# A change to a kernel

A Trainium2 kernel in raw Bass. Each change is traced through the code before it is run; then its result is given, and at the end why.

## The inputs

From the reference program:

~~~python
kernel_name = 'mk_gnn_resnorm_d2_gnn_r8_7e9587'
~~~

The reference program's inputs, by name, type and shape:

~~~text
x: float32 [12500, 96]
src: int32 [212500]
dst: int32 [212500]
edge_attr_96: float32 [212500, 96]
L0_gnn_W: float32 [96, 96]
L0_gnn_b: float32 [96]
L1_gnn_Wq: float32 [96, 96]
L1_gnn_bq: float32 [96]
L1_gnn_Wk: float32 [96, 96]
L1_gnn_bk: float32 [96]
L1_gnn_We: float32 [96, 96]
L1_gnn_be: float32 [96]
L1_gnn_Wv: float32 [96, 96]
L1_gnn_bv: float32 [96]
~~~

## The kernel

This version passes the check below. Parts that the changes do not touch are left out, as marked.

~~~python
from contextlib import ExitStack
import concourse.bass as bass
from concourse import mybir
from concourse.alu_op_type import AluOpType as ALU
FP32 = mybir.dt.float32
I32 = mybir.dt.int32
ACT = mybir.ActivationFunctionType
AX = mybir.AxisListType
DVE_ENGINE = mybir.EngineType.DVE
PE_ENGINE = mybir.EngineType.PE
POOL_ENGINE = mybir.EngineType.Pool
ACT_ENGINE = mybir.EngineType.Activation
SP_ENGINE = mybir.EngineType.SP
P = 128
NODES, EDGES, D, HEADS = 12500, 212500, 96, 8
HD = D // HEADS
NT = -(-NODES // P)
ET = -(-EDGES // P)
G = 4
NG = -(-ET // G)
TAIL_ROWS = -(-(EDGES - (ET - 1) * P) // 32) * 32
WIN = 64
CT = 4
CN = CT * P
NC = -(-NT // CT)
PER = -(-(CN * EDGES) // (NODES * G * P))
LAG = 4
# ... lines 28 to 40 stand in the diff
EPS_MSG, EPS_LN, EPS_Z, CLIP = 1e-7, 1e-5, 1e-6, 5.0
def tiles_of_group(g):
    return min(G, ET - g * G)
def tiles_of_chunk(c):
# ... lines 45 to 51 stand in the diff
            return ctx.enter_context(nc.sbuf_tensor(name, shape, dt))
        def ps(name, shape, dt=FP32):
            return ctx.enter_context(nc.psum_tensor(name, shape, dt))
        def sem(name):
            return ctx.enter_context(nc.semaphore(name))
        query = nc.dram_tensor("query", (NT * P + P, D), FP32, kind="Internal").ap()
        key_value = nc.dram_tensor("key_value", (NT * P, 2 * D), FP32, kind="Internal").ap()
        state0 = nc.dram_tensor("state0", (NT * P, 3 * D), FP32, kind="Internal").ap()
# ... lines 60 to 84 stand in the diff
        ys = sb("ys", [P, CT, D])
        outs = sb("outs", [P, 2, CT, D])
        bn = sb("bn", [P, CT, 6])
        mv = sb("mv", [P, CT, 2])
# ... lines 89 to 101 stand in the diff
        both = sb("both", [P, 2])
        lim = sb("lim", [P, 4])
        top1 = sb("top1", [1, 4])
        gneg = sb("gneg", [P, 1])
        flag = sb("flag", [1, 1], I32)
        xr = rows[:, :, :, :].rearrange("p a b c -> p (a b c)")[:, 0:R0 * G * D].rearrange(
            "p (a b c) -> p a b c", b=G, c=D)
        dst_i = qkv[:, :, :, :].rearrange("p a b c -> p (a b c)")[:, 0:NG * G].bitcast(I32)
        line = qkv[0:1, :, :, :].rearrange("p a b c -> p (a b c)")
# ... lines 111 to 118 stand in the diff
        ps_misc = banks[:, 7, :]
        ps_e = [banks[:, b, 0:G * D] for b in range(2)]
        ps_q = [banks[:, 2 + b, 0:G * D] for b in range(2)]
        ps_t = banks[:, 4, 0:2 * P]
        ps_sum1 = [banks[0:W1, 5 + b, 0:WIN] for b in range(2)]
        ps_z = banks[:, 7, 0:CT * W1].rearrange("p (a b) -> p a b", b=W1)
        s_src = [sem(f"s_src{b}") for b in range(2)]
        s_dst = sem("s_dst")
        s_x = [sem(f"s_x{b}") for b in range(XP)]
        s_w = sem("s_w")
        s_const = sem("s_const")
        s_init = sem("s_init")
        s_dve = sem("s_dve")
        s_both = sem("s_both")
# ... lines 133 to 137 left out
        s_wi = sem("s_wi")
        s_row = [sem(f"s_row{r}") for r in range(R0)]
        s_relu = sem("s_relu")
        s_exp = sem("s_exp")
        s_p = sem("s_p")
        s_oh = sem("s_oh")
        s_sum = sem("s_sum")
        s_add = sem("s_add")
        s_zero = sem("s_zero")
# ... lines 147 to 152 stand in the diff
        s_ve = sem("s_ve")
        s_var = sem("s_var")
        s_std = sem("s_std")
        s_norm = sem("s_norm")
# ... lines 157 to 165 left out
        s_oh1 = sem("s_oh1")
# ... lines 167 to 211 left out
        why = "first nodes of the groups are node numbers, and the ring's columns are below its length"
        def irregular(engine, kind):
            engine.wait_ge(s_flag, 1)
            return nc.values_load_multi_w_load_instructions(
                flag[0:1, 0:1], engines=[kind], min_val=0, max_val=1,
                skip_runtime_bounds_check_because="it is 0 or 1")[1][0]
        def group_values(kind, table, g, top):
            n = min(4, NG - g)
            return nc.values_load_multi_w_load_instructions(
                table[0:1, g:g + n], engines=[kind], min_val=0, max_val=top,
# ... lines 222 to 227 stand in the diff
            def store_tables(c):
                b, n = c % 2, tiles_of_chunk(c)
                sp.wait_ge(s_ev, c * CT + n)
                lo, hi = c * CN, c * CN + n * P
                sp.dma_start(query[lo:hi, :].rearrange("(k p) c -> p k c", p=P),
                             qkv[:, b, 0:n, 0:D]).then_inc(s_kvw[b], 16)
                sp.dma_start(key_value[lo:hi, :].rearrange("(k p) c -> p k c", p=P),
                             qkv[:, b, 0:n, D:3 * D]).then_inc(s_kvw[b], 16)
            def store_out(c):
                b, n = c % 2, tiles_of_chunk(c)
                sp.wait_ge(s_y2, c + 1)
                sp.dma_start(out[:, c * CT:c * CT + n, :], outs[:, b, 0:n, :]).then_inc(s_out[b], 16)
            def tables_written():
                for b in range(2):
                    sp.wait_ge(s_kvw[b], 32 * ((NC + 1 - b) // 2))
            sp.dma_start(src_i[:, 0:R0 * G], src_pt[:, 0:R0 * G]).then_inc(s_src[0], 16)
            sp.dma_start(dst_i[:, :], dst_pt).then_inc(s_dst, 16)
# ... lines 245 to 251 stand in the diff
            sp.wait_ge(s_init, 1)
            sp.dma_start(query[NT * P:NT * P + P, :], zeros[:, 0:D]).then_inc(s_pad, 16)
            def edge_by_edge(gathers, s_edge, s_loaded, s_done, s_stored, state, new_state, before_tile=None):
                with sp.Fori(0, NG) as g:
                    for k in range(G):
                        t = g * G + k
                        sp.dma_start(e_ids, ids[bass.ds(t, 1), :]).then_inc(s_edge, 16)
# ... lines 259 to 262 left out
                        with sp.Fori(0, P) as u:
                            src, dst = (nc.values_load_multi_w_load_instructions(
                                e_ids[0:1, bass.ds(u + lo, 1)], engines=[SP_ENGINE], min_val=0, max_val=NT * P - 1,
                                skip_runtime_bounds_check_because="ids are node numbers")[1][0] for lo in (0, P))
                            rows_of = {"src": src, "dst": dst, "edge": u}
                            for to, table, which in gathers:
                                sp.dma_start(to, table[bass.ds(rows_of[which], 1), :]).then_inc(s_loaded, 16)
                            sp.wait_ge(s_done, g * (G * P) + u + (k * P + 1))
                            sp.nop(nofuse=True)
                            sp.dma_start(state[bass.ds(dst, 1), :], new_state).then_inc(s_stored, 16)
                            sp.wait_ge(s_stored, g * (16 * G * P) + u * 16 + (k * 16 * P + 16))
                            sp.nop(nofuse=True)
            with sp.If(1 - irregular(sp, SP_ENGINE)):
# ... lines 276 to 281 left out
                def load_queries(g, node):
# ... lines 283 to 285 left out
                    for half in range(2):
                        sp.dma_start(qw[half * WIN:(half + 1) * WIN, r, half * D:(half + 1) * D],
                                     query[bass.ds(node, WIN), :]).then_inc(s_qw[r], 16)
# ... lines 289 to 294 left out
                for g in range(-QA, NG):
                    ahead_of = g + QA
                    if ahead_of < NG:
                        if ahead_of % 4 == 0:
                            nodes = group_values(SP_ENGINE, base, ahead_of, NT * P - 1)
# ... lines 300 to 302 left out
                    for c in range(NC):
                        if last_group(c) + 10 == g:
                            store_out(c)
                for c in range(NC):
                    if last_group(c) + 10 >= NG:
                        store_out(c)
                sp.nop(nofuse=True)
            with sp.If(irregular(sp, SP_ENGINE)):
                flat0 = state0.rearrange("(k p) c -> p k c", p=P)
                flat1 = state1.rearrange("(k p) c -> p k c", p=P)
                sp.dma_start(flat0, zeros[:, :].unsqueeze(1).to_broadcast([P, NT, 3 * D])).then_inc(s_prep, 16)
                sp.dma_start(flat1, zeros[:, 0:W1].unsqueeze(1).to_broadcast([P, NT, W1])).then_inc(s_prep, 16)
                sp.wait_ge(s_prep, 32)
# ... lines 316 to 329 stand in the diff
                    sp.dma_start(ea[0:D, 0, 0, :], edge_t[bass.ds(g, 1)].rearrange("a c n -> (a c) n")
                                 [:, k * P:(k + 1) * P]).then_inc(s_tin1, 16)
                    sp.wait_ge(s_pcp, g * G + (k + 1))
# ... lines 333 to 339 left out
                for c in range(NC):
                    lo, n = c * CN, tiles_of_chunk(c) * P
                    if c >= RINGC:
                        sp.wait_ge(s_zero1, c - RINGC + 2)
                    with nc.allow_non_contiguous_dma(reason="the ordered path turns its rows over"):
                        sp.dma_start(sums1[:, ring(c):ring(c) + n],
                                     state1[lo:lo + n, :].rearrange("n c -> c n")).then_inc(s_back1, 16)
                    store_out(c)
                sp.nop(nofuse=True)
            for b in range(2):
# ... lines 350 to 356 stand in the diff
                               base=0, pattern=[[-1, P]], channel_multiplier=1).then_inc(s_const, 1)
            pool.iota(done_to[:, :], pattern=[[CN, NG // PER + 2], [0, PER]], base=-CN,
                      channel_multiplier=0).then_inc(s_const, 1)
            def gather(g, r, to, table, s):
                for u in range(tiles_of_group(g)):
                    n = TAIL_ROWS if g * G + u == ET - 1 else P
                    pool.indirect_dma_start(
                        out=to[0:n, r, u, :], out_offset=None, in_=table,
                        in_offset=bass.IndirectOffsetOnAxis(ap=src_i[0:n, g * G + u:g * G + u + 1], axis=0)
# ... lines 366 to 370 left out
            with pool.If(1 - irregular(pool, POOL_ENGINE)):
# ... lines 372 to 374 left out
                for b in range(2):
                    pool.wait_ge(s_kvw[b], 32 * ((NC + 1 - b) // 2))
                for g in range(NG):
                    if g >= R1:
                        pool.wait_ge(s_vals, g - R1 + 1)
                    gather(g, g % R1, rows, key_value, s_row1[g % R1])
                pool.nop(nofuse=True)
        @block.tensor
        def _(pe):
            pe.wait_ge(s_const, 4)
            pe.wait_ge(s_both, 2)
            for j in range(2):
                last = nc.tensor.transpose(ps_misc[0:1, j * P:(j + 1) * P], both[:, j:j + 1], ident[:, :])
            last.then_inc(s_flat, 1)
            pe.wait_ge(s_top, 1)
# ... lines 390 to 408 stand in the diff
                if c:
                    pe.wait_ge(s_x1t, c)
                for u in range(tiles_of_chunk(c)):
                    last = nc.tensor.transpose(ps_xt[:, u * P:(u + 1) * P], x1[:, c * CT + u, :], ident[:, :])
                last.then_inc(s_xtr, 1)
            def project_nodes(c):
                pe.wait_ge(s_x1t, c + 1)
                for u in range(tiles_of_chunk(c)):
                    k = c * CT + u
# ... lines 418 to 421 left out
            def turn_sums(c, n_added):
                pe.wait_ge(s_add1, n_added)
                if c and c % RINGC == 0:
                    pe.wait_ge(s_fold1, c // RINGC)
                if c:
                    pe.wait_ge(s_quot, c)
                for u in range(tiles_of_chunk(c)):
                    lo = ring(c) + u * P
                    last = nc.tensor.transpose(ps_z[:, u, :], sums1[:, lo:lo + P], ident[0:W1, 0:W1])
# ... lines 431 to 461 stand in the diff
                pe.wait_ge(s_x1t, NC)
                pe.wait_ge(s_ev, NT)
                def edge_products(g):
# ... lines 465 to 468 left out
                    for u in range(tiles_of_group(g)):
                        last = nc.tensor.matmul(ps_e[b][:, u * D:(u + 1) * D], ea[:, r, u, :], we_sb[:, :],
                                                start=True, stop=True)
                    last.then_inc(s_ee, 1)
                def query_rows(g):
# ... lines 474 to 478 left out
                    for j in range(2):
                        last = nc.tensor.matmul(ps_q[b][:, 2 * j * D:2 * (j + 1) * D], onehot_t[:, b, j, :],
                                                qw[:, r, :], start=True, stop=True)
                    last.then_inc(s_qe, 1)
                def turn_onehot(g):
                    pe.wait_ge(s_oh1, g + 1)
                    if g:
                        pe.wait_ge(s_oht, g)
# ... lines 487 to 493 stand in the diff
                    pe.wait_ge(s_vals, g + 1)
# ... lines 495 to 501 stand in the diff
                edge_products(0)
                query_rows(0)
                turn_onehot(1)
                for g in range(NG + 1):
# ... lines 506 to 512 left out
                    for c in range(NC):
                        if last_group(c) + 3 == g:
                            turn_sums(c, last_group(c) + 1)
                for c in range(NC):
                    if last_group(c) + 3 > NG:
                        turn_sums(c, last_group(c) + 1)
# ... lines 519 to 524 stand in the diff
                with pe.Fori(0, NG * G) as t:
                    pe.wait_ge(s_tin1, t * 16 + 16)
                    nc.tensor.matmul(ps_e[0][:, 0:D], ea[:, 0, 0, :], we_sb[:, :], start=True,
                                     stop=True).then_inc(s_proj, 1)
                for c in range(NC):
                    pe.wait_ge(s_back1, 16 * (c + 1))
                    turn_sums(c, 0)
# ... lines 532 to 537 stand in the diff
                if c:
                    act.wait_ge(s_norm, c)
                nc.scalar.activation(std[:, 0:n], inv[:, 0:n], ACT.Sqrt).then_inc(s_std, 1)
            def copy_turned(c):
                n = tiles_of_chunk(c) * P
                act.wait_ge(s_xtr, c + 1)
                if c:
                    act.wait_ge(s_qkv, c * CT)
                nc.scalar.copy(x1t[0:D, 0:n], ps_xt[:, 0:n]).then_inc(s_x1t, 1)
            def copy_projected(c):
                if c >= 2:
                    act.wait_ge(s_kvw[c % 2], 32 * (c // 2))
                for u in range(tiles_of_chunk(c)):
                    k = c * CT + u
                    act.wait_ge(s_qkv, k + 1)
                    nc.scalar.copy(qkv[:, c % 2, u, :], ps_qkv[k % 2]).then_inc(s_ev, 1)
            def root1(c):
                n = tiles_of_chunk(c)
                act.wait_ge(s_var1, c + 1)
                nc.scalar.activation(std[:, 0:n], inv[:, 0:n], ACT.Sqrt).then_inc(s_std1, 1)
            with act.If(1 - irregular(act, ACT_ENGINE)):
                def relu_rows(g):
                    b, r, n = g % 2, g % R0, tiles_of_group(g)
                    act.wait_ge(s_row[r], 16 * G * (g // R0) + 16 * n)
                    if g >= 2:
                        act.wait_ge(s_p, g - 1)
                    nc.scalar.activation(relu[:, b, 0:n, :], xr[:, r, 0:n, :], ACT.Relu).then_inc(s_relu, 1)
                def exp_rows(g):
                    b, n = g % 2, tiles_of_group(g)
# ... lines 567 to 569 left out
                    nc.scalar.activation(ex[:, b, 0:n, 0:D], relu[:, b, 0:n, :], ACT.Exp,
                                         bias=gneg[:, :]).then_inc(s_exp, 1)
# ... lines 572 to 581 stand in the diff
                for g in range(NG):
                    if g + 1 < NG:
# ... lines 584 to 590 stand in the diff
                    if g >= 2:
                        act.wait_ge(s_qe, g - 1)
                    nc.scalar.copy(onehot_t[:, g % 2, :, :].rearrange("p a b -> p (a b)"), ps_t).then_inc(s_oht, 1)
                def exp_scores(g):
                    b, n = g % 2, tiles_of_group(g)
# ... lines 596 to 598 left out
                    nc.scalar.activation(vals[:, b, 0:n, D:W1], score[:, b, 0:n, :], ACT.Exp).then_inc(s_exp1, 1)
                copy_onehot(0)
                copy_onehot(1)
                for g in range(NG):
# ... lines 603 to 605 left out
                    for c in range(NC):
                        if last_group(c) + 6 == g:
                            root1(c)
                for c in range(NC):
                    if last_group(c) + 6 >= NG:
                        root1(c)
                act.nop(nofuse=True)
            with act.If(irregular(act, ACT_ENGINE)):
                with act.Fori(0, NG * G * P) as n:
# ... lines 615 to 620 stand in the diff
                with act.Fori(0, NG * G) as t:
                    act.wait_ge(s_proj, t + 1)
                    nc.scalar.copy(prod[:, 0, 0, :], ps_e[0][:, 0:D]).then_inc(s_pcp, 1)
# ... lines 624 to 626 left out
                for c in range(NC):
# ... lines 628 to 630 left out
        def _(dve):
            chain = [0]
            def link(ins):
                chain[0] += 1
                ins.then_inc(s_dve, 1)
                dve.wait_ge(s_dve, chain[0])
# ... lines 637 to 640 left out
            V.memset(mt[D:D + 1, :], 1.0)
            V.memset(x1t[D:D + 1, :], 1.0)
# ... lines 643 to 681 stand in the diff
            link(V.tensor_scalar(top1[:, 3:4], top1[:, 0:1], LIMIT, None, ALU.is_gt))
            V.tensor_tensor(flag[:, :], top1[:, 3:4], top1[:, 1:2], ALU.max).then_inc(s_flag, 1)
# ... lines 684 to 704 stand in the diff
                    last = V.bn_aggr(mv[:, u, :], bn[:, u, :])
                last.then_inc(s_ag, 1)
                dve.wait_ge(s_ag, c + 1)
                V.tensor_scalar(inv[:, 0:n], mv[:, 0:n, 1], EPS_LN, None, ALU.add).then_inc(s_ve, 1)
                dve.wait_ge(s_ve, c + 1)
                V.reciprocal(inv[:, 0:n], inv[:, 0:n]).then_inc(s_var, 1)
# ... lines 711 to 717 stand in the diff
                n = tiles_of_chunk(c)
                o = ring(c)
                dve.wait_ge(s_z, c + 1)
                V.memset(sums1[:, o:o + n * P], 0.0).then_inc(s_zero1, 1)
                V.tensor_scalar(zr[:, 0:n, :], ps_z[:, 0:n, D:W1], EPS_Z, None, ALU.add).then_inc(s_zr, 1)
                dve.wait_ge(s_zr, 2 * c + 1)
                V.reciprocal(zr[:, 0:n, :], zr[:, 0:n, :]).then_inc(s_zr, 1)
                dve.wait_ge(s_zr, 2 * c + 2)
                V.tensor_tensor(ys[:, 0:n, :].rearrange("p k (h d) -> p k h d", d=HD),
                                ps_z[:, 0:n, 0:D].rearrange("p k (h d) -> p k h d", d=HD),
                                zr[:, 0:n, :].unsqueeze(3).to_broadcast([P, n, HEADS, HD]), ALU.mult).then_inc(s_quot, 1)
                dve.wait_ge(s_quot, c + 1)
                V.tensor_tensor(ys[:, 0:n, :], ys[:, 0:n, :], x1[:, c * CT:c * CT + n, :], ALU.add).then_inc(s_res, 1)
            def out_stats(c):
                n = tiles_of_chunk(c)
                dve.wait_ge(s_res, c + 1)
                for u in range(n):
                    last = V.bn_stats(bn[:, u, :], ys[:, u, :])
                last.then_inc(s_bn1, 1)
                dve.wait_ge(s_bn1, c + 1)
                for u in range(n):
                    last = V.bn_aggr(mv[:, u, :], bn[:, u, :])
                last.then_inc(s_ag1, 1)
                dve.wait_ge(s_ag1, c + 1)
                V.tensor_scalar(inv[:, 0:n], mv[:, 0:n, 1], EPS_LN, None, ALU.add).then_inc(s_ve1, 1)
                dve.wait_ge(s_ve1, c + 1)
                V.reciprocal(inv[:, 0:n], inv[:, 0:n]).then_inc(s_var1, 1)
            def out_norm(c):
# ... lines 746 to 748 left out
                for u in range(tiles_of_chunk(c)):
                    last = V.tensor_scalar(outs[:, c % 2, u, :], ys[:, u, :], mv[:, u, 0:1], std[:, u:u + 1],
                                           ALU.subtract, ALU.mult)
                last.then_inc(s_y2, 1)
            with dve.If(1 - irregular(dve, DVE_ENGINE)):
                def weigh_rows(g):
                    b, n = g % 2, tiles_of_group(g)
# ... lines 756 to 799 stand in the diff
                    dve.wait_ge(s_row1[r], 16 * G * (g // R1) + 16 * n)
                    dve.wait_ge(s_qe, g + 1)
                    V.tensor_tensor(prod[:, b, 0:n, :], rows[:, r, 0:n, 0:D],
                                    ps_q[b][:, 0:n * D].rearrange("p (a b) -> p a b", b=D), ALU.mult).then_inc(s_pk, 1)
                def weigh_values(g):
                    b, r, n = g % 2, g % R1, tiles_of_group(g)
                    dve.wait_ge(s_exp1, g + 1)
                    V.tensor_tensor(vals[:, b, 0:n, 0:D].rearrange("p a (h d) -> p a h d", d=HD),
                                    rows[:, r, 0:n, D:2 * D].rearrange("p a (h d) -> p a h d", d=HD),
                                    vals[:, b, 0:n, D:W1].unsqueeze(3).to_broadcast([P, n, HEADS, HD]),
                                    ALU.mult).then_inc(s_vals, 1)
                def edge_scores(g):
                    b, n = g % 2, tiles_of_group(g)
                    dve.wait_ge(s_pk, g + 1)
                    V.tensor_tensor(prod[:, b, 0:n, :], prod[:, b, 0:n, :],
                                    ps_e[b][:, 0:n * D].rearrange("p (a b) -> p a b", b=D), ALU.mult).then_inc(s_pe, 1)
                def add_values(g, at):
# ... lines 817 to 821 left out
                    acc = sums1[:, bass.ds(at, WIN)]
                    V.tensor_tensor(acc, acc, ps_sum1[g % 2], ALU.add).then_inc(s_add1, 1)
                def head_sums(g):
                    b, n = g % 2, tiles_of_group(g)
                    dve.wait_ge(s_pe, g + 1)
                    V.tensor_reduce(score[:, b, 0:n, :], prod[:, b, 0:n, :].rearrange("p a (h d) -> p a h d", d=HD),
                                    AX.X, ALU.add).then_inc(s_red, 1)
                def clip_scores(g):
                    b, n = g % 2, tiles_of_group(g)
# ... lines 831 to 833 left out
                def fold_ring1(c):
                    dve.wait_ge(s_add1, last_group(c) + 1)
                    link(V.tensor_tensor(sums1[:, 0:WIN], sums1[:, 0:WIN], sums1[:, RN:SW], ALU.add))
                    V.memset(sums1[:, RN:SW], 0.0).then_inc(s_fold1, 1)
                def out_stages(at):
                    for c in range(NC):
                        if last_group(c) == at and c and c % RINGC == 0:
                            fold_ring1(c)
                        if last_group(c) + 2 == at:
                            quotients(c)
                        if last_group(c) + 3 == at:
                            out_stats(c)
# ... lines 846 to 853 stand in the diff
                    if 0 < g <= NG:
                        weigh_values(g - 1)
                    if g < NG:
                        edge_scores(g)
                    if g >= 2:
                        if (g - 2) % 4 == 0:
                            cols = group_values(DVE_ENGINE, slot, g - 2, RN - 1)
                        add_values(g - 2, cols[(g - 2) % 4])
# ... lines 862 to 868 stand in the diff
                        out_stages(g - 2)
                for at in range(NG, NG + 6):
                    out_stages(at)
                V.memset(lim[:, 0:1], 0.0)
            with dve.If(irregular(dve, DVE_ENGINE)):
                top, weight, weighted = (e_state[:, k * D:(k + 1) * D] for k in range(3))
                m = e_row[:, 0:D]
                with dve.Fori(0, NG * G * P) as n:
                    dve.wait_ge(s_load, n * 32 + 32)
                    V.tensor_scalar(m, m, 0.0, EPS_MSG, ALU.max, ALU.add).then_inc(s_one, 1)
# ... lines 879 to 886 left out
                    V.tensor_tensor(weight, weight, e_diff[:, 0:D], ALU.mult)
                    V.tensor_tensor(weighted, weighted, e_diff[:, 0:D], ALU.mult)
                    V.tensor_tensor(m, m, e_diff[:, D:2 * D], ALU.mult).then_inc(s_one, 1)
                    dve.wait_ge(s_one, n * 5 + 4)
                    V.tensor_tensor(weight, weight, e_diff[:, D:2 * D], ALU.add).then_inc(s_one, 1)
# ... lines 892 to 901 stand in the diff
                    dve.wait_ge(s_load1, n * 64 + 64)
                    V.tensor_tensor(e_query, e_query, e_row[:, 0:D], ALU.mult).then_inc(s_one1, 1)
                    dve.wait_ge(s_one1, n * 5 + 1)
                    V.tensor_tensor(e_query, e_query, e_proj, ALU.mult).then_inc(s_one1, 1)
                    dve.wait_ge(s_one1, n * 5 + 2)
                    V.tensor_reduce(e_score, e_query.rearrange("p (h d) -> p h d", d=HD), AX.X, ALU.add).then_inc(s_one1, 1)
# ... lines 908 to 910 left out
                    V.tensor_tensor(e_row[:, D:2 * D].rearrange("p (h d) -> p h d", d=HD),
                                    e_row[:, D:2 * D].rearrange("p (h d) -> p h d", d=HD),
                                    e_score.unsqueeze(2).to_broadcast([1, HEADS, HD]), ALU.mult).then_inc(s_one1, 1)
                    V.tensor_tensor(total, total, e_score, ALU.add).then_inc(s_one1, 1)
                    dve.wait_ge(s_one1, n * 5 + 5)
                    V.tensor_tensor(e_state[:, 0:D], e_state[:, 0:D], e_row[:, D:2 * D], ALU.add).then_inc(s_new1, 1)
                for c in range(NC):
                    if c and c % RINGC == 0:
                        V.memset(lim[:, 0:1], 0.0).then_inc(s_fold1, 1)
# ... lines 920 to 922 left out
                V.memset(lim[:, 0:1], 0.0)
def kernel(x, src, dst, edge_attr_96, L0_gnn_W, L0_gnn_b, L1_gnn_Wq, L1_gnn_bq, L1_gnn_Wk, L1_gnn_bk,
# ... lines 925 to 928 left out
    x, src, dst, edge, w0, b0, wq, bq, wk, bk, we, be, wv, bv = (
# ... lines 930 to 932 left out
    x_pad = np.concatenate([x, np.zeros((NT * P - NODES, D), x.dtype)])
    src = np.concatenate([src, np.zeros(n_rows - EDGES, src.dtype)]).reshape(NG * G, P)
    dst = np.concatenate([dst, np.full(n_rows - EDGES, NODES, dst.dtype)]).reshape(NG * G, P)
# ... lines 936 to 942 stand in the diff
        "in_ids": np.concatenate([src, dst], axis=1),
        "in_edge_t": edge.reshape(NG, G * P, D).transpose(0, 2, 1),
        "in_w0": np.concatenate([w0, b0[None]]),
        "in_wqkv": np.concatenate([np.concatenate([wq, wk, wv], axis=1), np.concatenate([bq, bk, bv])[None]]),
        "in_we": np.concatenate([we, be[None]]),
# ... lines 948 to 952 left out
    out = nc.dram_tensor("out", (P, NT, D), FP32, kind="ExternalOutput").ap()
    build(nc, *aps, out)
    got = run_bass_kernel_spmd(nc, [arrays], core_ids=[0]).results[0]["out"]
    return np.ascontiguousarray(got.transpose(1, 0, 2).reshape(NT * P, D)[:NODES])
~~~

## The check

Each version is built for the chip and then run in the instruction-level simulator with its race detector on. The run must end, and the outputs must be finite and agree with the reference within bounds. A version can fail by a data race, a semaphore race, a deadlock, NaN or inf, wrong values, a read of memory that it has not written, or a refusal by the build. The simulator fills memory that was never written with NaN and refuses most reads of bytes that still belong to an earlier tile.

## Change 1, to the kernel above

~~~diff
--- before.py
+++ after.py
@@ -28,13 +28,15 @@
 RINGC = 4
 RN = RINGC * CN
 SW = RN + WIN
+SLOTS = RINGC * CT
+W0 = 2 * D
 R0 = 8
 R1 = 6
 RO = 4
 RE = 4
 QA = 3
 XP = 7
-XN = NT * P // XP
+XN = NT // XP
 W1 = D + HEADS
 TINY = 1e-37
 LIMIT = 64.0
@@ -45,7 +47,7 @@
     return min(CT, NT - c * CT)
 def last_group(c):
     return min(PER * (c + 1) + LAG, NG - 1)
-def build(nc, x, x_t, src_pt, dst_pt, first, ids, edge_t, w0, wqkv, we, out):
+def build(nc, x, src_pt, dst_pt, first, ids, edge_t, w0, wqkv, we, out):
     ctx = ExitStack()
     with ctx:
         def sb(name, shape, dt=FP32):
@@ -60,25 +62,27 @@
         state1 = nc.dram_tensor("state1", (NT * P, W1), FP32, kind="Internal").ap()
         projection = nc.dram_tensor("projection", (P, D), FP32, kind="Internal").ap()
         x1 = sb("x1", [P, NT, D])
-        xt = sb("xt", [D, NT * P])
-        sums0 = sb("sums0", [D, 2, SW])
+        sums0 = sb("sums0", [P, SLOTS * W0])
         sums1 = sb("sums1", [W1, SW])
         rows = sb("rows", [P, R1, G, 2 * D])
         src_i = sb("src_i", [P, NG * G], I32)
         rel = sb("rel", [P, NG, G])
+        lane = sb("lane", [P, NG, G])
         base = sb("base", [P, NG], I32)
         slot = sb("slot", [1, NG], I32)
+        halves = sb("halves", [1, NG, 2], I32)
         done_to = sb("done_to", [P, (NG // PER + 2) * PER], I32)
         ahead = sb("ahead", [P, NG])
         relu = sb("relu", [P, 2, G, D])
         ex = sb("ex", [P, 2, G, 2 * D])
-        onehot = sb("onehot", [P, RO, G, WIN])
+        onehot = sb("onehot", [P, RO, G, P])
         onehot_t = sb("onehot_t", [P, 2, 2, P])
         ea = sb("ea", [D + 1, RE, G, P])
         qw = sb("qw", [P, RE, 2 * D])
         prod = sb("prod", [P, 2, G, D])
         score = sb("score", [P, 2, G, HEADS])
         vals = sb("vals", [P, 2, G, W1])
+        merged = sb("merged", [P, CT, D])
         mt = sb("mt", [D + 1, CN])
         x1t = sb("x1t", [D + 1, CN])
         qkv = sb("qkv", [P, 2, CT, 3 * D])
@@ -89,13 +93,12 @@
         inv = sb("inv", [P, CT])
         std = sb("std", [P, CT])
         zr = sb("zr", [P, CT, HEADS])
-        iota_i = sb("iota_i", [P, WIN], I32)
-        iota_w = sb("iota_w", [P, WIN])
+        iota_i = sb("iota_i", [P, P], I32)
+        iota_w = sb("iota_w", [P, P])
         ident = sb("ident", [P, P])
         zeros = sb("zeros", [P, 3 * D])
         ones = sb("ones", [1, P])
         w0_sb = sb("w0_sb", [D + 1, D])
-        wi_sb = sb("wi_sb", [D, D])
         wqkv_sb = sb("wqkv_sb", [D + 1, 3 * D])
         we_sb = sb("we_sb", [D + 1, D])
         xmax = sb("xmax", [P, XP])
@@ -111,8 +114,11 @@
         e_ids = line[:, 0:2 * P].bitcast(I32)
         e_state, e_row, e_diff, e_query, e_proj, e_prod = (
             line[:, lo * D:hi * D] for lo, hi in ((3, 6), (6, 8), (8, 10), (10, 11), (11, 12), (12, 13)))
+        onehot1 = onehot[:, :, :, :].rearrange("p a b c -> p (a b c)")[:, 0:RO * G * WIN].rearrange(
+            "p (a b c) -> p a b c", b=G, c=WIN)
         banks = ps("banks", [P, 8, 512])
-        ps_sum0 = [banks[0:D, b, 0:2 * WIN].rearrange("p (a b) -> p a b", b=WIN) for b in range(2)]
+        ps_sum0 = [banks[:, b, 0:W0] for b in range(2)]
+        ps_mt = banks[0:D, 6, :]
         ps_y = banks[:, 2, 0:CT * D].rearrange("p (a b) -> p a b", b=D)
         ps_xt = banks[0:D, 3, :]
         ps_qkv = [banks[:, 4 + b, 0:3 * D] for b in range(2)]
@@ -147,6 +153,9 @@
         s_back0 = sem("s_back0")
         s_ma = sem("s_ma")
         s_msg = sem("s_msg")
+        s_mtr = sem("s_mtr")
+        s_mt = sem("s_mt")
+        s_yx = sem("s_yx")
         s_y = sem("s_y")
         s_bn = sem("s_bn")
         s_ag = sem("s_ag")
@@ -222,6 +231,9 @@
                 skip_runtime_bounds_check_because=why)[1]
         def ring(c):
             return (c % RINGC) * CN
+        def slots(c, n):
+            lo = (c % RINGC) * CT * W0
+            return sums0[:, lo:lo + n * W0].rearrange("p (k c) -> p k c", c=W0)
         block = ctx.enter_context(nc.Block())
         @block.sync
         def _(sp):
@@ -245,7 +257,8 @@
             sp.dma_start(base[:, :], first.to_broadcast([P, NG])).then_inc(s_dst, 16)
             sp.dma_start(src_i[:, R0 * G:NG * G], src_pt[:, R0 * G:NG * G]).then_inc(s_src[1], 16)
             for b in range(XP):
-                sp.dma_start(xt[:, b * XN:(b + 1) * XN], x_t[:, b * XN:(b + 1) * XN]).then_inc(s_x[b], 16)
+                sp.dma_start(x1[:, b * XN:(b + 1) * XN, :], x[b * XN * P:(b + 1) * XN * P, :].rearrange(
+                    "(k p) c -> p k c", p=P)).then_inc(s_x[b], 16)
             sp.dma_start(w0_sb[:, :], w0).then_inc(s_w, 16)
             sp.dma_start(wqkv_sb[:, :], wqkv).then_inc(s_w, 16)
             sp.dma_start(we_sb[:, :], we).then_inc(s_w, 16)
@@ -316,14 +329,11 @@
                 edge_by_edge([(e_row[:, 0:D], x, "src"), (e_state, state0, "dst")], s_eids, s_load, s_new,
                              s_store, state0, e_state)
                 for c in range(NC):
-                    lo, n = c * CN, tiles_of_chunk(c) * P
+                    lo, n = c * CN, tiles_of_chunk(c)
                     if c >= RINGC:
                         sp.wait_ge(s_zero, c - RINGC + 2)
-                    for j in range(2):
-                        with nc.allow_non_contiguous_dma(reason="the ordered path turns its rows over"):
-                            sp.dma_start(sums0[:, j, ring(c):ring(c) + n],
-                                         state0[lo:lo + n, (j + 1) * D:(j + 2) * D].rearrange("n c -> c n")
-                                         ).then_inc(s_back0, 16)
+                    sp.dma_start(slots(c, n), state0[lo:lo + n * P, D:3 * D].rearrange("(k p) c -> p k c", p=P)
+                                 ).then_inc(s_back0, 16)
                     store_tables(c)
                 tables_written()
                 def project(g, k):
@@ -350,7 +360,7 @@
                 sp.wait_ge(s_out[b], 16 * ((NC + 1 - b) // 2))
         @block.gpsimd
         def _(pool):
-            pool.iota(iota_i[:, :], pattern=[[1, WIN]], base=0, channel_multiplier=0).then_inc(s_const, 1)
+            pool.iota(iota_i[:, :], pattern=[[1, P]], base=0, channel_multiplier=0).then_inc(s_const, 1)
             pool.memset(ident[:, :], 1.0).then_inc(s_const, 1)
             pool.wait_ge(s_const, 2)
             pool.affine_select(out=ident[:, :], in_=ident[:, :], compare_op=ALU.is_equal, fill=0.0,
@@ -390,19 +400,21 @@
             pe.wait_ge(s_init, 1)
             nc.tensor.matmul(ps_misc[:, 2 * P:2 * P + 1], ones[:, :], top1[:, 2:3], start=True,
                              stop=True).then_inc(s_spread, 1)
-            pe.wait_ge(s_wi, 2)
+            pe.wait_ge(s_wi, 1)
             pe.wait_ge(s_w, 48)
-            for b in range(XP):
-                pe.wait_ge(s_x[b], 16)
-            def nodes_out(c):
+            def turn_merged(c):
                 pe.wait_ge(s_msg, c + 1)
                 if c:
-                    pe.wait_ge(s_norm, c)
+                    pe.wait_ge(s_mt, c)
                 for u in range(tiles_of_chunk(c)):
-                    k = c * CT + u
-                    nc.tensor.matmul(ps_y[:, u, :], mt[:, u * P:(u + 1) * P], w0_sb[:, :], start=True, stop=False)
-                    last = nc.tensor.matmul(ps_y[:, u, :], xt[:, k * P:(k + 1) * P], wi_sb[:, :],
-                                            start=False, stop=True)
+                    last = nc.tensor.transpose(ps_mt[:, u * P:(u + 1) * P], merged[:, u, :], ident[:, :])
+                last.then_inc(s_mtr, 1)
+            def nodes_out(c):
+                pe.wait_ge(s_mt, c + 1)
+                if c:
+                    pe.wait_ge(s_yx, c)
+                for u in range(tiles_of_chunk(c)):
+                    last = nc.tensor.matmul(ps_y[:, u, :], mt[:, u * P:(u + 1) * P], w0_sb[:, :], start=True, stop=True)
                 last.then_inc(s_y, 1)
             def turn_nodes(c):
                 pe.wait_ge(s_norm, c + 1)
@@ -431,31 +443,29 @@
                 last.then_inc(s_z, 1)
             with pe.If(1 - irregular(pe, PE_ENGINE)):
                 def sum_rows(g):
-                    b, r = g % 2, g % RO
+                    b, r, n = g % 2, g % RO, tiles_of_group(g)
                     pe.wait_ge(s_oh, g + 1)
-                    pe.wait_ge(s_exp, g + 1)
+                    pe.wait_ge(s_p, g + 1)
                     if g >= 2:
                         pe.wait_ge(s_add, g - 1)
-                    n = tiles_of_group(g)
-                    for j in range(2):
-                        if j:
-                            pe.wait_ge(s_p, g + 1)
-                        for u in range(n):
-                            last = nc.tensor.matmul(ps_sum0[b][:, j, :], ex[:, b, u, j * D:(j + 1) * D],
-                                                    onehot[:, r, u, :], start=u == 0, stop=u == n - 1)
+                    for u in range(n):
+                        last = nc.tensor.matmul(ps_sum0[b], onehot[:, r, u, :], ex[:, b, u, :],
+                                                start=u == 0, stop=u == n - 1)
                     last.then_inc(s_sum, 1)
                 def node_stages(at):
                     for c in range(NC):
                         if last_group(c) + 1 == at:
+                            turn_merged(c)
+                        if last_group(c) + 3 == at:
                             nodes_out(c)
-                        if last_group(c) + 5 == at:
+                        if last_group(c) + 7 == at:
                             turn_nodes(c)
-                        if last_group(c) + 6 == at:
+                        if last_group(c) + 8 == at:
                             project_nodes(c)
                 for g in range(NG):
                     sum_rows(g)
                     node_stages(g - 1)
-                for at in range(NG - 1, NG + 6):
+                for at in range(NG - 1, NG + 9):
                     node_stages(at)
                 pe.wait_ge(s_add, NG)
                 pe.wait_ge(s_norm, NC)
@@ -487,7 +497,7 @@
                     for j in range(2):
                         last = nc.tensor.transpose(
                             ps_t[:, j * P:(j + 1) * P],
-                            onehot[:, g % RO, 2 * j:2 * j + 2, :].rearrange("p a b -> p (a b)"), ident[:, :])
+                            onehot1[:, g % RO, 2 * j:2 * j + 2, :].rearrange("p a b -> p (a b)"), ident[:, :])
                     last.then_inc(s_tr1, 1)
                 def sum_values(g):
                     b, n = g % 2, tiles_of_group(g)
@@ -495,7 +505,7 @@
                     if g >= 2:
                         pe.wait_ge(s_add1, g - 1)
                     for u in range(n):
-                        last = nc.tensor.matmul(ps_sum1[b], vals[:, b, u, :], onehot[:, g % RO, u, :],
+                        last = nc.tensor.matmul(ps_sum1[b], vals[:, b, u, :], onehot1[:, g % RO, u, :],
                                                 start=u == 0, stop=u == n - 1)
                     last.then_inc(s_sum1, 1)
                 turn_onehot(0)
@@ -519,6 +529,7 @@
                 pe.nop(nofuse=True)
             with pe.If(irregular(pe, PE_ENGINE)):
                 for c in range(NC):
+                    turn_merged(c)
                     nodes_out(c)
                     turn_nodes(c)
                     project_nodes(c)
@@ -532,6 +543,12 @@
                 pe.nop(nofuse=True)
         @block.scalar
         def _(act):
+            def copy_merged(c):
+                n = tiles_of_chunk(c) * P
+                act.wait_ge(s_mtr, c + 1)
+                if c:
+                    act.wait_ge(s_y, c)
+                nc.scalar.copy(mt[0:D, 0:n], ps_mt[:, 0:n]).then_inc(s_mt, 1)
             def root(c):
                 n = tiles_of_chunk(c)
                 act.wait_ge(s_var, c + 1)
@@ -572,10 +589,12 @@
                 def node_stages(at):
                     for c in range(NC):
                         if last_group(c) + 2 == at:
+                            copy_merged(c)
+                        if last_group(c) + 4 == at:
                             root(c)
-                        if last_group(c) + 5 == at:
+                        if last_group(c) + 7 == at:
                             copy_turned(c)
-                        if last_group(c) + 6 == at:
+                        if last_group(c) + 8 == at:
                             copy_projected(c)
                 act.wait_ge(s_gneg, 1)
                 relu_rows(0)
@@ -584,7 +603,7 @@
                         relu_rows(g + 1)
                     exp_rows(g)
                     node_stages(g - 2)
-                for at in range(NG - 2, NG + 6):
+                for at in range(NG - 2, NG + 9):
                     node_stages(at)
                 def copy_onehot(g):
                     act.wait_ge(s_tr1, g + 1)
@@ -615,6 +634,7 @@
                     act.wait_ge(s_diff, n + 1)
                     nc.scalar.activation(e_diff, e_diff, ACT.Exp).then_inc(s_eexp, 1)
                 for c in range(NC):
+                    copy_merged(c)
                     root(c)
                     copy_turned(c)
                     copy_projected(c)
@@ -643,39 +663,51 @@
             V.memset(qw[:, :, :], 0.0)
             V.memset(both[:, :], 0.0)
             V.memset(onehot[:, :, :, :], 0.0).then_inc(s_init, 1)
-            V.memset(sums0[:, :, :], 0.0).then_inc(s_zero, 1)
+            V.memset(sums0[:, :], 0.0).then_inc(s_zero, 1)
             V.memset(sums1[:, :], 0.0).then_inc(s_zero1, 1)
             dve.wait_ge(s_const, 4)
             V.tensor_copy(iota_w[:, :], iota_i[:, :])
             dve.wait_ge(s_dst, 32)
             first_node = base[:, :].unsqueeze(2).to_broadcast([P, NG, G])
             V.tensor_scalar(slot[:, :], base[0:1, :], RN - 1, None, ALU.bitwise_and)
+            half = V.tensor_scalar(halves[:, :, 0], base[0:1, :], WIN, None, ALU.add)
+            V.tensor_scalar(lane[:, :, :].rearrange("p a b -> p (a b)").bitcast(I32), dst_i[:, :], P - 1, None,
+                            ALU.bitwise_and)
+            link(half)
             shift = PER - 1 - LAG
             V.tensor_tensor(ahead[:, :], base[:, :], done_to[:, shift:shift + NG], ALU.subtract)
             link(V.tensor_tensor(rel[:, :, :], dst_i[:, :].rearrange("p (g k) -> p g k", k=G), first_node,
                                  ALU.subtract))
+            V.tensor_copy(lane[:, :, :], lane[:, :, :].bitcast(I32))
+            V.tensor_scalar(halves[:, :, 1], base[0:1, :], 7, SLOTS - 1, ALU.arith_shift_right, ALU.bitwise_and)
+            link(V.tensor_scalar(halves[:, :, 0], halves[:, :, 0], 7, SLOTS - 1, ALU.arith_shift_right,
+                                 ALU.bitwise_and))
+            V.tensor_scalar(halves[:, :, :], halves[:, :, :], W0, None, ALU.mult)
             V.tensor_reduce(lim[:, 0:1], rel[:, :, :], AX.XY, ALU.max)
             V.tensor_reduce(lim[:, 1:2], rel[:, :, :], AX.XY, ALU.min)
             V.tensor_reduce(lim[:, 2:3], ahead[:, :], AX.X, ALU.max)
             link(V.tensor_reduce(lim[:, 3:4], ahead[:, :], AX.X, ALU.min))
             V.tensor_scalar(lim[:, 0:1], lim[:, 0:1], float(WIN - 1), None, ALU.is_gt)
             V.tensor_scalar(lim[:, 1:2], lim[:, 1:2], 0.0, None, ALU.is_lt)
-            V.tensor_scalar(lim[:, 2:3], lim[:, 2:3], float(RN - WIN), None, ALU.is_gt)
+            V.tensor_scalar(lim[:, 2:3], lim[:, 2:3], float(RN - WIN - CN), None, ALU.is_gt)
             link(V.tensor_scalar(lim[:, 3:4], lim[:, 3:4], 0.0, None, ALU.is_lt))
             dve.wait_ge(s_init, 1)
             V.tensor_reduce(both[:, 1:2], lim[:, :], AX.X, ALU.max).then_inc(s_both, 1)
-            def make_onehot(g, s):
+            def make_onehot0(g):
                 n = tiles_of_group(g)
-                V.tensor_tensor(onehot[:, g % RO, 0:n, :], iota_w[:, :].unsqueeze(1).to_broadcast([P, n, WIN]),
-                                rel[:, g, 0:n].unsqueeze(2).to_broadcast([P, n, WIN]), ALU.is_equal).then_inc(s, 1)
+                V.tensor_tensor(onehot[:, g % RO, 0:n, :], iota_w[:, :].unsqueeze(1).to_broadcast([P, n, P]),
+                                lane[:, g, 0:n].unsqueeze(2).to_broadcast([P, n, P]), ALU.is_equal).then_inc(s_oh, 1)
+            def make_onehot1(g):
+                n = tiles_of_group(g)
+                V.tensor_tensor(onehot1[:, g % RO, 0:n, :], iota_w[:, 0:WIN].unsqueeze(1).to_broadcast([P, n, WIN]),
+                                rel[:, g, 0:n].unsqueeze(2).to_broadcast([P, n, WIN]), ALU.is_equal).then_inc(s_oh1, 1)
             for b in range(XP):
                 dve.wait_ge(s_x[b], 16)
-                last = V.tensor_reduce(xmax[0:D, b:b + 1], xt[:, b * XN:(b + 1) * XN], AX.X, ALU.max)
+                last = V.tensor_reduce(xmax[:, b:b + 1], x1[:, b * XN:(b + 1) * XN, :], AX.XY, ALU.max)
             link(last)
-            V.tensor_reduce(both[0:D, 0:1], xmax[0:D, :], AX.X, ALU.max).then_inc(s_both, 1)
+            V.tensor_reduce(both[:, 0:1], xmax[:, :], AX.X, ALU.max).then_inc(s_both, 1)
             dve.wait_ge(s_w, 48)
             V.tensor_scalar(wqkv_sb[:, 0:D], wqkv_sb[:, 0:D], float(HD) ** -0.5, None, ALU.mult).then_inc(s_wi, 1)
-            V.tensor_tensor(wi_sb[:, :], w0_sb[0:D, :], ident[0:D, 0:D], ALU.add).then_inc(s_wi, 1)
             dve.wait_ge(s_flat, 1)
             link(V.tensor_reduce(top1[:, 0:2], ps_misc[0:1, 0:2 * P].rearrange("p (a b) -> p a b", b=P), AX.X, ALU.max))
             V.tensor_scalar(top1[:, 2:3], top1[:, 0:1], 0.0, -1.0, ALU.max, ALU.mult).then_inc(s_top, 1)
@@ -684,21 +716,28 @@
             dve.wait_ge(s_spread, 1)
             V.tensor_copy(gneg[:, :], ps_misc[:, 2 * P:2 * P + 1]).then_inc(s_gneg, 1)
             def messages(c):
-                o, n = ring(c), tiles_of_chunk(c) * P
+                n = tiles_of_chunk(c)
+                total, weighted = slots(c, n)[:, :, 0:D], slots(c, n)[:, :, D:W0]
+                to = merged[:, 0:n, :]
                 if c:
-                    dve.wait_ge(s_y, c)
-                V.tensor_scalar(mt[0:D, 0:n], sums0[:, 0, o:o + n], TINY, None, ALU.max).then_inc(s_ma, 1)
-                dve.wait_ge(s_ma, 2 * c + 1)
-                V.reciprocal(mt[0:D, 0:n], mt[0:D, 0:n]).then_inc(s_ma, 1)
-                dve.wait_ge(s_ma, 2 * c + 2)
-                V.tensor_tensor(mt[0:D, 0:n], mt[0:D, 0:n], sums0[:, 1, o:o + n], ALU.mult).then_inc(s_msg, 1)
-                dve.wait_ge(s_msg, c + 1)
-                V.memset(sums0[:, :, o:o + n], 0.0).then_inc(s_zero, 1)
+                    dve.wait_ge(s_mtr, c)
+                V.tensor_scalar(to, total, TINY, None, ALU.max).then_inc(s_ma, 1)
+                dve.wait_ge(s_ma, 3 * c + 1)
+                V.reciprocal(to, to).then_inc(s_ma, 1)
+                dve.wait_ge(s_ma, 3 * c + 2)
+                V.tensor_tensor(to, to, weighted, ALU.mult).then_inc(s_ma, 1)
+                dve.wait_ge(s_ma, 3 * c + 3)
+                V.tensor_tensor(to, to, x1[:, c * CT:c * CT + n, :], ALU.add).then_inc(s_msg, 1)
+                V.memset(slots(c, n), 0.0).then_inc(s_zero, 1)
             def node_stats(c):
                 n = tiles_of_chunk(c)
                 dve.wait_ge(s_y, c + 1)
+                if c:
+                    dve.wait_ge(s_norm, c)
+                V.tensor_tensor(ys[:, 0:n, :], ps_y[:, 0:n, :], x1[:, c * CT:c * CT + n, :], ALU.add).then_inc(s_yx, 1)
+                dve.wait_ge(s_yx, c + 1)
                 for u in range(n):
-                    last = V.bn_stats(bn[:, u, :], ps_y[:, u, :])
+                    last = V.bn_stats(bn[:, u, :], ys[:, u, :])
                 last.then_inc(s_bn, 1)
                 dve.wait_ge(s_bn, c + 1)
                 for u in range(n):
@@ -711,7 +750,7 @@
             def node_norm(c):
                 dve.wait_ge(s_std, c + 1)
                 for u in range(tiles_of_chunk(c)):
-                    last = V.tensor_scalar(x1[:, c * CT + u, :], ps_y[:, u, :], mv[:, u, 0:1], std[:, u:u + 1],
+                    last = V.tensor_scalar(x1[:, c * CT + u, :], ys[:, u, :], mv[:, u, 0:1], std[:, u:u + 1],
                                            ALU.subtract, ALU.mult)
                 last.then_inc(s_norm, 1)
             def quotients(c):
@@ -756,44 +795,45 @@
                     dve.wait_ge(s_exp, g + 1)
                     V.scalar_tensor_tensor(out=ex[:, b, 0:n, D:2 * D], in0=relu[:, b, 0:n, :], scalar=EPS_MSG,
                                            in1=ex[:, b, 0:n, 0:D], op0=ALU.add, op1=ALU.mult).then_inc(s_p, 1)
-                def add_rows(g, at):
+                def add_rows(g, low, high):
                     dve.wait_ge(s_sum, g + 1)
                     if g:
                         dve.wait_ge(s_add, g)
                     else:
                         dve.wait_ge(s_zero, 1)
-                    acc = sums0[:, :, bass.ds(at, WIN)]
-                    V.tensor_tensor(acc, acc, ps_sum0[g % 2], ALU.add).then_inc(s_add, 1)
-                def fold_ring(c):
-                    dve.wait_ge(s_add, last_group(c) + 1)
-                    link(V.tensor_tensor(sums0[:, :, 0:WIN], sums0[:, :, 0:WIN], sums0[:, :, RN:SW], ALU.add))
-                    link(V.memset(sums0[:, :, RN:SW], 0.0))
+                    acc = sums0[0:WIN, bass.ds(low, W0)]
+                    V.tensor_tensor(acc, acc, ps_sum0[g % 2][0:WIN, :], ALU.add)
+                    acc = sums0[WIN:P, bass.ds(high, W0)]
+                    V.tensor_tensor(acc, acc, ps_sum0[g % 2][WIN:P, :], ALU.add).then_inc(s_add, 1)
                 def node_stages(at):
                     for c in range(NC):
                         if last_group(c) == at:
-                            if c and c % RINGC == 0:
-                                fold_ring(c)
                             dve.wait_ge(s_add, at + 1)
                             messages(c)
-                        if last_group(c) + 2 == at:
+                        if last_group(c) + 4 == at:
                             node_stats(c)
-                        if last_group(c) + 4 == at:
+                        if last_group(c) + 6 == at:
                             node_norm(c)
-                make_onehot(0, s_oh)
-                make_onehot(1, s_oh)
+                make_onehot0(0)
+                make_onehot0(1)
                 for g in range(NG + 1):
                     if g < NG:
                         weigh_rows(g)
                     if g + 2 < NG:
                         if g >= 2:
                             dve.wait_ge(s_sum, g - 1)
-                        make_onehot(g + 2, s_oh)
+                        make_onehot0(g + 2)
                     if g:
-                        if (g - 1) % 4 == 0:
-                            cols = group_values(DVE_ENGINE, slot, g - 1, RN - 1)
-                        add_rows(g - 1, cols[(g - 1) % 4])
+                        if (g - 1) % 2 == 0:
+                            m = 2 * min(2, NG - g + 1)
+                            ats = nc.values_load_multi_w_load_instructions(
+                                halves[0:1, g - 1:g - 1 + m // 2, :].rearrange("p a b -> p (a b)"),
+                                engines=[DVE_ENGINE], min_val=0, max_val=(SLOTS - 1) * W0,
+                                skip_runtime_bounds_check_because=why)[1]
+                        k = 2 * ((g - 1) % 2)
+                        add_rows(g - 1, ats[k], ats[k + 1])
                         node_stages(g - 1)
-                for at in range(NG, NG + 5):
+                for at in range(NG, NG + 7):
                     node_stages(at)
                 def key_products(g):
                     b, r, n = g % 2, g % R1, tiles_of_group(g)
@@ -846,8 +886,9 @@
                         if last_group(c) + 5 == at:
                             out_norm(c)
                 dve.wait_ge(s_sum, NG)
-                make_onehot(0, s_oh1)
-                make_onehot(1, s_oh1)
+                dve.wait_ge(s_norm, NC)
+                make_onehot1(0)
+                make_onehot1(1)
                 for g in range(NG + 2):
                     if g < NG:
                         key_products(g)
@@ -862,7 +903,7 @@
                     if g < NG:
                         head_sums(g)
                     if g + 2 < NG:
-                        make_onehot(g + 2, s_oh1)
+                        make_onehot1(g + 2)
                     if g < NG:
                         clip_scores(g)
                     if g >= 2:
@@ -892,10 +933,11 @@
                     V.tensor_tensor(weighted, weighted, m, ALU.add).then_inc(s_new, 1)
                     dve.wait_ge(s_one, n * 5 + 5)
                 for c in range(NC):
-                    dve.wait_ge(s_back0, 32 * (c + 1))
+                    dve.wait_ge(s_back0, 16 * (c + 1))
                     messages(c)
                     node_stats(c)
                     node_norm(c)
+                dve.wait_ge(s_norm, NC)
                 e_score = e_prod[:, 0:HEADS]
                 total = e_state[:, D:W1]
                 with dve.Fori(0, NG * G * P) as n:
@@ -936,7 +978,6 @@
     edge = np.concatenate([edge, np.zeros((n_rows - EDGES, D), edge.dtype)])
     arrays = {
         "in_x": x_pad,
-        "in_x_t": x_pad.T,
         "in_src": src.T,
         "in_dst": dst.T,
         "in_first": dst.reshape(NG, G * P)[:, 0].reshape(1, NG),
~~~

### Trace

1. The diff, in order.
   - Constants: SLOTS = 16, W0 = 192, XN = 98 // 7 = 14. `x_t` leaves `build`.
   - Buffers: `xt` and `wi_sb` removed; `sums0` becomes [128, 3072]; `lane`, `halves`, `merged` added; `onehot` widened to 128 columns, with view `onehot1`; iota widened.
   - PSUM: `ps_sum0` in banks 0 and 1 with 192 columns; `ps_mt` in bank 6.
   - Semaphores: `s_mtr`, `s_mt`, `s_yx` added; `s_ma` counts 3 per chunk; `s_wi` counts 1.
   - SP: x goes into `x1`; the ordered path reloads by `slots`.
   - PE: `turn_merged`, `nodes_out`, `sum_rows`, new stage offsets. ACT: `copy_merged`, offsets.
   - DVE: index set-up, one-hots, `messages`, `node_stats`, `node_norm`, `add_rows`, loads of `halves`, `fold_ring` gone, waits on `s_norm`.
   - Host: `in_x_t` gone.

2. Space. `xt` gave up 98·128·4 = 50176 bytes per partition. The additions (`lane` 6656, `onehot` 4096, `halves` 3328, `merged` 1536, iota 512) are far smaller, and `sums0` shrinks. No sum is needed.

3. Input. Seven DMAs each write 14 tiles of `x1`, 98 in all. DVE executes `dve.wait_ge(s_x[b], 16)` for every b before the maximum, so `messages` reads landed rows. PE lost its `s_x` waits together with the reads of `xt`; its first read of `x1` in `turn_nodes` follows `s_norm`. `both` has 128 written rows, and its memset is covered by `dve.wait_ge(s_init, 1)`.

4. Is the index set-up ordered? `link(half)` is written after the `lane` operation but increments on `half`, so the wait alone does not cover `lane`. `ahead` and `rel` follow, and `link(rel)` waits for an instruction queued behind `lane`; the Trainium skill gives VectorE as a strict FIFO. The in-place `V.tensor_copy(lane...)` comes only after that wait. `halves` column 0 was linked, both columns are shifted, the second is linked, then the product with 192 follows. The later `link` of the `lim` reductions waits behind the product before any register load. The arithmetic values are small integers, below 2^24, so exact in the fp32 ALU.

5. Do the two slot values address the right node? Take base = 128q + r. For r = 10 the window is lanes 10..73; (base+64)>>7 = q and base>>7 = q, so both halves use slot q. For r = 100 lanes 100..127 belong to q and lanes 0..35 to q+1; low = q+1, high = q. Largest offset 15·192 = 2880, plus 192 = 3072, the exact width. Untouched lanes receive added zeros. `lane` and `iota_w` compare node modulo 128, and `sum_rows` forms onehotᵀ·ex as [128, 192], one bank.

6. Does the clear collide with later adds? NG = 416, PER = 17. Chunk c is cleared after group 17c+21. At g = 17c+22 the `done_to` column is g+12 = 17c+34, giving 512(c+1), and the `ahead` check demands base at or above it. The largest window before the clear reaches 512c+1472+63, still in chunk c+2, so four chunks do not alias. The typical `ahead` is about 150 to 630 for evenly spread destinations, against the bound 1472, so the tighter bound is not expected to divert the run.

7. `add_rows`: the first TT writes partitions 0..63 and has no increment; the second writes 64..127 and increments `s_add`. FIFO completion makes the second cover the first, and the next call waits `s_add >= g`. Each has one SBUF and one PSUM input starting in the same partition. Register loads: at g = 1 four values for groups 0 and 1; at g = 415, `m = 2 * min(2, 2)` loads groups 414 and 415; g = 416 uses k = 2.

8. `messages`, c = 0: `s_ma` 1, 2, 3, then `s_msg`; c = 1 waits 4, 5, 6. The memset of the slots comes after `s_ma` 3c+3, when both reads of the slots are complete. `merged` is rewritten only after `s_mtr >= c`. Algebra: (m + x)W0 + b0 + x equals the former product with W0 + I. The ones row of `mt` remains; its memset comes before `s_init`, which PE waits on.

9. PSUM and new handoffs. `ps_mt`: PE waits `s_mt >= c` before rewriting bank 6, ACT waits `s_mtr >= c+1`. `mt`: ACT waits `s_y >= c`. Bank 2: PE waits `s_yx >= c`. `ys`: DVE waits `s_norm >= c` before overwriting, which also protects `mv`. Could phase two hit bank 6, as `ps_sum1[1]`, early? PE waits `s_x1t >= NC` and `s_ev >= NT`, later on ACT than every `copy_merged`. DVE now waits `s_norm >= NC` before the second phase uses `ys`.

10. Deadlock, chunk 0, last group 21. DVE runs `messages` in trip 22; PE transposes in trip 23 after `sum_rows(23)`, whose `s_add >= 22` is met before `messages`. ACT copies in trip 25, PE `nodes_out` in trip 25, DVE `node_stats` in trip 26, ACT `root` in trip 27, DVE `node_norm` in trip 28, PE `turn_nodes` in trip 29, ACT `copy_turned` in trip 30. Each consumer's earlier queue work needs only groups already issued.

11. The tail is tighter: last groups are 412 for chunk 23 and 415 for chunk 24. DVE: messages(24) at 415, stats(23) 416, norm(23) 418, stats(24) 419, norm(24) 421. PE: turn_merged(23) 413, nodes_out(23) 415, turn_merged(24) 416, nodes_out(24) 418, turn_nodes(23) 419, project(23) 420, turn_nodes(24) 422, project(24) 423. ACT: copy_merged(23) 414, root(23) 416, copy_merged(24) 417, copy_turned(23) 419 then root(24) 419. messages(24) needs turn_merged(23), which is earlier. nodes_out(24) needs stats(23) and copy_merged(24), both earlier. root(24) needs stats(24), fed by nodes_out(24), ahead of turn_nodes(23) on PE. No cycle appears, and the ranges to 422, 424 and 424 include every stage.

12. One-hot reuse. `make_onehot0(g+2)` waits `s_sum >= g-1`, the reader of the same slot modulo 4. `onehot1` overlays it only after `s_sum >= NG`. Group 415 fills one tile of slot 3; the other three keep group 411's values, which are written. Padded edges carry node 12500, lane 84, a discarded row. The bodies on the left-out lines (exp's wait, projection's waits) cannot be checked.

13. The ordered path: `slots(c, n)` is [128, n, 192], matching state0 columns D to 3D; one DMA per chunk agrees with `16 * (c + 1)`; `s_zero` still grows once per chunk.

14. Weighing: no fault was found. The riskiest new access is the half-partition add at two register-held slots; `dve.wait_ge(s_add, g)` and the `ahead` bound close it. The forecast is a pass.

Verdict before the run: it passes the check (chance of passing: 88 in 100).

### Result

The version passed the check. It also gave the right result on a Trainium2 chip.

## Why change 1 passed

A near version failed with a data race:

~~~text
RaceCondition: Single-core race (core 0)
WRITE(ys) without proper synchronization with prior op READ(ys) which is DVE instruction #2189, but this WRITE is only synchronized with DVE instructions through #2188.
Prior Instruction I-46063 : DVE TensorScalarPtr wait:S[s_std]>=24 out=[dt.float32@x1_set+8832:[[9408, 128], [1, 96]]] in=[dt.float32@ys_set:[[384, 128], [1, 96]], dt.float32@mv_set:[[8, 128], [1, 1]], dt.float32@std_set:[[4, 128], [1, 1]]] op0=AluOpType.subtract reverse0=False op1=AluOpType.mult reverse1=False apply_transpose=False is_tensor_scalar_addr=False is_scalar_tensor_tensor=False is_tensor_tensor_scan=False negate_second_output=False 
[cut]
~~~

From that version to this one:

~~~diff
--- before.py
+++ after.py
@@ -733,4 +733,6 @@
                 n = tiles_of_chunk(c)
                 dve.wait_ge(s_y, c + 1)
+                if c:
+                    dve.wait_ge(s_norm, c)
                 V.tensor_tensor(ys[:, 0:n, :], ps_y[:, 0:n, :], x1[:, c * CT:c * CT + n, :], ALU.add).then_inc(s_yx, 1)
                 dve.wait_ge(s_yx, c + 1)
@@ -885,4 +887,5 @@
                             out_norm(c)
                 dve.wait_ge(s_sum, NG)
+                dve.wait_ge(s_norm, NC)
                 make_onehot1(0)
                 make_onehot1(1)
@@ -935,4 +938,5 @@
                     node_stats(c)
                     node_norm(c)
+                dve.wait_ge(s_norm, NC)
                 e_score = e_prod[:, 0:HEADS]
                 total = e_state[:, D:W1]
~~~

The move of the `nodes_out` result from PSUM into `ys` is the place that could break. Before, `node_norm` read `ps_y`, and PE held back the next write with `pe.wait_ge(s_norm, c)`. Now PE waits for `s_yx` in its place, so `node_stats` on DVE must itself wait for the earlier `node_norm`. The line `dve.wait_ge(s_norm, c)` does this.

The near version lacked it. Its message names a read of `ys` with `wait:S[s_std]>=24` that writes `x1_set+8832`. As an element offset, 8832 / 96 = 92, the first tile of chunk 23, so the reader is `node_norm(23)`. The unnamed writer is likely the `ys` tensor_tensor of `node_stats(24)`. The last groups are 412 and 415, so these stages run at 418 and 419, past the last trip, with no DVE wait in between that covers the read. Earlier chunks are 17 groups apart, and the waits of the group work between them likely cover the read.

The message states the rule: the write was synchronized only through #2188, and the read is #2189. The checker wants a wait that covers it, even on one engine. With c = 24 the new wait needs `s_norm` at 24, which the last tile of `node_norm(23)` gives. Whether the near version would go wrong on a chip: not run.

The trace in hindsight. Step 9 decided it: `ys` is held by "DVE waits `s_norm >= c` before overwriting", the very line the near version lacked. Step 11 placed norm(23) at 418 and stats(24) at 419, the likely racing pair, but used this only for deadlock. Step 14 named the half-partition add as riskiest, whereas the near version broke at `ys`. 

Step 12 left the omitted bodies open, and step 6 assumed evenly spread destinations. The pass settles the omitted bodies only on the path that ran, and does not by itself show which path that was. The ordered path of step 13 was likely not taken, so it stays unsettled.

To carry over. When a result moves from PSUM, guarded by another engine's wait, into an SBUF buffer that one engine both rewrites and reads, check for a completion wait between the last read and the next rewrite, above all in the drain after the main loop, where stages come close together.
